# A change to a kernel

A Trainium2 kernel in raw Bass. Each change is traced through the code before it is run; then its result is given, and at the end why.

## The inputs

From the reference program:

~~~python
kernel_name = 'mk_sandwich_d1_jaxref_r8_345f2d'
~~~

The reference program's inputs, by name, type and shape:

~~~text
L0_attn_x: float32 [4, 256, 256]
L0_attn_norm_w: float32 [256]
L0_attn_in_proj_w: float32 [1024, 256]
L0_attn_conv_w: float32 [512, 1, 4]
L0_attn_conv_b: float32 [512]
L0_attn_x_proj_w: float32 [33, 512]
L0_attn_dt_w: float32 [512, 1]
L0_attn_dt_b: float32 [512]
L0_attn_A_log: float32 [512, 16]
L0_attn_D_param: float32 [512]
L0_attn_out_proj_w: float32 [256, 512]
L0_ffn_router_weight: float32 [32, 256]
L0_ffn_e_bias: float32 [32]
L0_ffn_Wg: float32 [32, 176, 256]
L0_ffn_Wu: float32 [32, 176, 256]
L0_ffn_Wd: float32 [32, 256, 176]
L0_ffn_sWg: float32 [352, 256]
L0_ffn_sWu: float32 [352, 256]
L0_ffn_sWd: float32 [256, 352]
~~~

## The kernel

This version passes the check below. Parts that the changes do not touch are left out, as marked.

~~~python
# ... lines 1 to 3 stand in the diff
from concourse import mybir
ALU = mybir.AluOpType
ACT = mybir.ActivationFunctionType
AX = mybir.AxisListType
F32 = mybir.dt.float32
F32R = mybir.dt.float32r
BF16 = mybir.dt.bfloat16
P = 128
BATCH, SEQ, D = 4, 256, 256
TOK = BATCH * SEQ
NT = TOK // P
HALF = 512
NH = TOK // HALF
TPH = NT // NH
KD = D // P
# ... lines 19 to 22 left out
NX = 2 * NS + 1
EPS = 1e-5
E, I, SI = 32, 176, 352
NG, TKG, TOPK = 8, 4, 8
GE = E // NG
SCALE = 2.5
NBS = (SI + P - 1) // P
NBE = E * I // P
assert NBE * P == E * I
NB = NBS + NBE
WB = 2 * KD * P + D
RING = 3
assert NBS == RING
# ... lines 36 to 45 stand in the diff
WARM0, WARM1, WARM2, WARM3 = 6, 8, 5, 6
MARK, NO_SCORE = -3.0e38, 3.0e38
OFF_NW = 0
OFF_CONV = OFF_NW + KD
OFF_CB = OFF_CONV + NQ * KC
OFF_XP = OFF_CB + NQ
OFF_DTW = OFF_XP + NQ * NX
OFF_DTB = OFF_DTW + NQ
OFF_AL = OFF_DTB + NQ
# ... lines 55 to 61 stand in the diff
        def sem(name):
            return ctx.enter_context(nc.semaphore(name))
        x_sb = sb("x_sb", [P, NT, D])
        x1 = sb("x1", [P, NT, D])
        wout = sb("wout", [P, NQ, D])
        par = sb("par", [P, NPAR])
        idn = sb("idn", [P, P])
        eb = sb("eb", [P, E])
        stats = sb("stats", [P, NT, 6])
        mv = sb("mv", [P, NT, 2])
        sd = sb("sd", [P, NT])
        rstd = sb("rstd", [P, NT])
        dv = sb("dv", [P, NT, 2])
        sdv = sb("sdv", [P, NT, 2])
        rdv = sb("rdv", [P, NT, 2])
        a_sb = sb("a_sb", [P, NQ * NS])
        xc = sb("xc", [P, NQ, TOK])
        sz = sb("sz", [P, NQ, TOK])
        ddiag = sb("ddiag", [P, NQ, P])
        selrow = sb("selrow", [NX, P])
        selc = sb("selc", [3 * 2 * NS, NS, P], BF16)
        with ExitStack() as early:
            def sbe(name, shape, dt=F32):
                return early.enter_context(nc.sbuf_tensor(name, shape, dt))
            xn = sbe("xn", [P, NT, D])
            cacc = sbe("cacc", [P, 2, TOK])
            win = sbe("win", [P, KD, 2 * DI])
            gap = 2 * NS // 4 * TOK - (NT * D + 2 * TOK + KD * 2 * DI)
            sbe("gap", [P, gap])
            xnh = sbe("xnh", [P, KD, TOK], F32R)
            xnl = sbe("xnl", [P, KD, TOK], F32R)
            winh = sbe("winh", [P, KD, 2 * DI], F32R)
            winl = sbe("winl", [P, KD, 2 * DI], F32R)
        with ExitStack() as scanning:
            def sbs(name, shape, dt=F32):
                return scanning.enter_context(nc.sbuf_tensor(name, shape, dt))
            bbc = sbs("bbc", [P, NS, TOK])
            xs = sbs("xs", [NX, TOK])
            xdt = sbs("xdt", [P, TOK])
            c3 = sbs("c3", [3 * 2 * NS, TOK], BF16)
            sp_abs = sbs("sp_abs", [P, TOK])
            sp_exp = sbs("sp_exp", [P, TOK])
            sp_w = sbs("sp_w", [P, TOK])
            sp_relu = sbs("sp_relu", [P, TOK])
            dt = sbs("dt", [P, 2, TOK])
            dtu = sbs("dtu", [P, 2, TOK])
            dbu = sbs("dbu", [P, 4, TOK])
            with ExitStack() as splitting:
                cmid = splitting.enter_context(nc.sbuf_tensor("cmid", [2 * NS, TOK], BF16))
                cres = splitting.enter_context(nc.sbuf_tensor("cres", [2 * NS, 2, TOK], F32))
            hs = sbs("hs", [P, 4, TOK])
# ... lines 113 to 129 stand in the diff
        hbuf = sb("hbuf", [P, 2, HALF])
        hh = sb("hh", [P, 2, HALF], F32R)
        hl = sb("hl", [P, 2, HALF], F32R)
        sfc = rt[:, 9, :]
# ... lines 134 to 139 stand in the diff
        s_id = sem("ident_loaded")
# ... lines 141 to 147 stand in the diff
        dve_step = sem("dve_step")
        s_var = sem("variance_ready")
        s_sd = sem("deviation_ready")
        s_x1 = sem("x1_ready")
        s_xn = sem("xn_ready")
        s_tp = sem("transposed")
        s_xnh = sem("xn_high_ready")
# ... lines 155 to 190 left out
        s_tp2 = sem("xf_transposed")
        s_lg = sem("logits_done")
        s_sc = sem("scores_ready")
        s_cmb = sem("combine_ready")
        s_cT = sem("combine_transposed")
        s_rwh = sem("router_weights_high_ready")
        s_rwl = sem("router_weights_low_ready")
# ... lines 198 to 207 stand in the diff
        s_h = sem("h_ready")
        s_hh = sem("h_high_ready")
        s_hl = sem("h_low_ready")
        s_wld = [sem(f"expert_weights_loaded{k}") for k in range(RING)]
        s_wh = sem("w_high_ready")
        s_wl = sem("w_low_ready")
        s_acc = sem("sums_copied")
# ... lines 215 to 220 left out
        def _(sp):
            xt = x.rearrange("b s d -> (b s) d").rearrange("(t p) d -> p t d", p=P)
            def load_x(g):
                sp.dma_start(x_sb[:, g * TPH:(g + 1) * TPH, :], xt[:, g * TPH:(g + 1) * TPH, :]).then_inc(s_x[g], 16)
            def load_w_in(g):
                sp.dma_start(win[:, :, g * DI:(g + 1) * DI], w_in[:, :, g * DI:(g + 1) * DI]).then_inc(s_win[g], 16)
            load_x(0)
            sp.dma_start(idn[:], ident_d).then_inc(s_id, 16)
            sp.dma_start(par[:], params).then_inc(s_par, 16)
# ... lines 230 to 232 left out
            sp.dma_start(selrow[:], sel_row_d).then_inc(s_sel, 16)
            sp.dma_start(selc[:], sel_c_d).then_inc(s_sel, 16)
            sp.dma_start(wout[:], w_out).then_inc(s_wout, 16)
            sp.dma_start(eb[:], e_bias.rearrange("(a e) -> a e", a=1).to_broadcast([P, E])).then_inc(s_wout, 16)
            sp.wait_ge(s_xs, 1)
            sp.dma_start(b_scratch, xs[0:NS, :]).then_inc(s_bw, 16)
            sp.wait_ge(s_bw, 16)
            sp.wait_ge(s_winl, 2)
            for k in range(4):
                if k:
                    sp.wait_ge(s_bbc, 16 * k)
                if k == 2:
                    sp.wait_ge(s_inp, 2 * NQ)
# ... lines 246 to 261 stand in the diff
                sp.dma_start(ot[:, g * TPH:(g + 1) * TPH, :], xn2[:, g * TPH:(g + 1) * TPH, :]).then_inc(s_out, 16)
            sp.wait_ge(s_out, 16 * NH)
        @block.tensor
        def _(pe):
            def keep_warm(n, bank, moving, cols):
                for _ in range(n):
                    nc.tensor.matmul(ps[:, bank, 0:cols], idn[:], moving, start=True, stop=True)
            pe.wait_ge(s_id, 16)
            keep_warm(WARM0, 7, idn[:], P)
            for g in range(NH):
                if g:
                    keep_warm(WARM1, 7, idn[:], P)
                for t in range(g * TPH, (g + 1) * TPH):
                    pe.wait_ge(s_xn, t + 1)
                    for k in range(KD):
                        mm = nc.tensor.transpose(ps[:, 2 * g + k, (t % TPH) * P:(t % TPH + 1) * P],
                                                 xn[:, t, k * P:(k + 1) * P], idn[:])
                mm.then_inc(s_tp, 1)
            keep_warm(WARM1, 7, idn[:], P)
            def in_proj(j):
                slot = IN_SLOT[j]
                rows = slice(j * P, (j + 1) * P)
                for h in range(NH):
                    if j == 0:
                        pe.wait_ge(s_xnl, KD * (h + 1))
                    cols = slice(h * HALF, (h + 1) * HALF)
                    for k in range(KD):
                        for n, (w, r) in enumerate(((winh, xnh), (winh, xnl), (winl, xnh))):
                            mm = nc.tensor.matmul(ps[:, 2 * slot + h, :], w[:, k, rows], r[:, k, cols],
                                                  start=(k == 0 and n == 0), stop=(k == KD - 1 and n == 2))
                mm.then_inc(s_inp, 1)
            def x_proj(j):
                pe.wait_ge(s_xc, j + 1)
                for h in range(NH):
                    mm = nc.tensor.matmul(ps[0:NX, 2 + h, :], par[:, OFF_XP + j * NX:OFF_XP + (j + 1) * NX],
                                          xc[:, j, h * HALF:(h + 1) * HALF], start=(j == 0), stop=(j == NQ - 1))
                mm.then_inc(s_xp, 1)
# ... lines 299 to 314 left out
            for h in range(NH):
                mm = nc.tensor.matmul(ps[:, 2 + h, :], selrow[:], xs[:, h * HALF:(h + 1) * HALF], start=True, stop=True)
            mm.then_inc(s_dtb, 1)
# ... lines 318 to 320 left out
            def c_bcast(n, wait):
                pe.wait_ge(*wait)
                for h in range(NH):
                    lhs = selc[:, n, :] if not in_loop(n) else selc[:, bass.ds(n, 1), :].rearrange("p a b -> p (a b)")
                    mm = nc.tensor.matmul(ps[:, 4 + h, :], lhs, c3[:, h * HALF:(h + 1) * HALF], start=True, stop=True)
                mm.then_inc(s_cb, 1)
            def y_skip(q, piece):
                cols = bass.ds(piece * QUARTER, QUARTER) if in_loop(piece) else slice(piece * QUARTER, (piece + 1) * QUARTER)
                nc.tensor.matmul(pair(3)[:, cols], ddiag[:, q, :], xc[:, q, cols], start=False, stop=False,
                                 skip_group_check=True)
            def y_add(slot, wait, first=False, last=False):
                pe.wait_ge(*wait)
                for h in range(NH):
                    mm = nc.tensor.matmul(ps[:, 6 + h, :], idn[:], hs[:, slot, h * HALF:(h + 1) * HALF],
                                          start=first, stop=last, skip_group_check=True)
                mm.then_inc(s_y, 1)
            pe.wait_ge(s_z, NQ)
            for q in range(NQ):
                for k in range(4):
                    u = NS * q + k
                    c_bcast(k, (s_hc, u) if u else (s_c3, 1))
                    if u == 0:
                        keep_warm(WARM2, 7, xc[:, 0, 0:HALF], HALF)
                    if k == 1 and q:
                        pe.wait_ge(s_yz, q)
                    if u:
                        y_add((k - 1) % 4, (s_hc, u), first=(k == 1), last=(k == 0))
# ... lines 348 to 351 left out
                with pe.Fori(1, 4) as j:
# ... lines 353 to 357 left out
            def out_proj(t, blocks):
                for q in blocks:
                    mm = nc.tensor.matmul(ps[:, t, 0:D], sz[:, q, t * P:(t + 1) * P], wout[:, q, :],
                                          start=(q == 0), stop=(q == NQ - 1))
                return mm
            def y_add_half(h):
                pe.wait_ge(s_hc, NS * NQ + h)
                nc.tensor.matmul(ps[:, 6 + h, :], idn[:], hs[:, 3, h * HALF:(h + 1) * HALF], start=False, stop=True,
# ... lines 366 to 372 left out
            for t in range(1, TPH):
                out_proj(t, range(NQ)).then_inc(s_o, 1)
            y_add_half(1)
            out_proj(TPH, range(NQ - 1))
            pe.wait_ge(s_yz, NQ + 1)
            out_proj(TPH, [NQ - 1]).then_inc(s_o, 1)
            for t in range(TPH + 1, NT):
                out_proj(t, range(NQ)).then_inc(s_o, 1)
            def transpose_xf(g):
                for t in range(g * TPH, (g + 1) * TPH):
                    pe.wait_ge(s_xf, t + 1)
                    for k in range(KD):
                        mm = nc.tensor.transpose(ps[:, 2 * k + g, (t % TPH) * P:(t % TPH + 1) * P],
                                                 xn2[:, t, k * P:(k + 1) * P], idn[:])
                mm.then_inc(s_tp2, 1)
            def logits(h):
                pe.wait_ge(s_xl, KD * (h + 1))
                pe.wait_ge(s_rwl, 1)
                cols = slice(h * HALF, (h + 1) * HALF)
                for k in range(KD):
                    for n, (w, r) in enumerate(((rwh, xfh), (rwh, xfl), (rwl, xfh))):
                        mm = nc.tensor.matmul(ps[0:E, LOGIT_BANK[h], :], w[:, k, :], r[:, k, cols],
                                              start=(k == 0 and n == 0), stop=(k == KD - 1 and n == 2))
                mm.then_inc(s_lg, 1)
# ... lines 397 to 419 stand in the diff
                    pe.wait_ge(s_sg, step - 1)
                for k in range(KD):
# ... lines 422 to 437 stand in the diff
                    mm = three(ps[:, 2 * dblk + half, :], slice(2 * KD * P + dblk * P, 2 * KD * P + (dblk + 1) * P),
                               hh[:, par2, :], hl[:, par2, :], slot, first, last)
                mm.then_inc(s_d, 1)
            def shared_down(i):
                down(i // NBS, i % 2, i % NBS, i + 1, i % NBS == 0, False)
            transpose_xf(0)
            keep_warm(WARM3, 1, idn[:], P)
            pe.wait_ge(s_xl, KD)
            for i in range(LEAD):
# ... lines 447 to 453 stand in the diff
                    transpose_xf(1)
                if i == NBS:
# ... lines 456 to 472 stand in the diff
                    bank, col = SUM_PLACE[t]
                    for k in range(KD):
                        mm = nc.tensor.transpose(ps[:, bank, col + k * P:col + (k + 1) * P],
# ... lines 476 to 491 stand in the diff
        @block.scalar
        def _(act):
            def deviations_x(g):
                ts = slice(g * TPH, (g + 1) * TPH)
                act.wait_ge(s_var, g + 1)
                nc.scalar.activation(sdv[:, ts, :], dv[:, ts, :], ACT.Sqrt).then_inc(s_sd, 1)
            def w_in_high(g):
                act.wait_ge(s_win[g], 16)
                nc.scalar.copy(winh[:, :, g * DI:(g + 1) * DI], win[:, :, g * DI:(g + 1) * DI]).then_inc(s_winh, 1)
            def xn_high(g):
                act.wait_ge(s_tp, g + 1)
                for k in range(KD):
                    nc.scalar.activation(xnh[:, k, g * HALF:(g + 1) * HALF], ps[:, 2 * g + k, :], ACT.Copy,
# ... lines 505 to 512 left out
            def first_tap(j):
                slot = IN_SLOT[j]
# ... lines 515 to 517 left out
                nc.scalar.activation(cacc[:, j % 2, :], pair(slot), ACT.Identity,
# ... lines 519 to 556 left out
            nc.scalar.copy(xs[:], ps[0:NX, 2:4, :].rearrange("p a b -> p (a b)")).then_inc(s_xs, 1)
# ... lines 558 to 561 left out
            nc.scalar.copy(xdt[:], pair(1)).then_inc(s_xdt, 1)
# ... lines 563 to 565 left out
            def decay(q, n, slot, wait):
                act.wait_ge(*wait)
                dst = pair(slot).rearrange("p (b s) -> p b s", b=BATCH)[:, :, 1:SEQ]
                src = dt[:, q % 2, :].rearrange("p (b s) -> p b s", b=BATCH)[:, :, 1:SEQ]
                sc = a_sb[:, bass.ds(n + NS * q, 1)] if in_loop(n) else a_sb[:, NS * q + n:NS * q + n + 1]
                nc.scalar.activation(dst, src, ACT.Exp, scale=sc).then_inc(s_da, 1)
# ... lines 572 to 574 left out
            for q in range(NQ):
# ... lines 576 to 581 left out
                with act.Fori(1, 4) as j:
                    for k in range(4):
                        decay(q, 4 * j + k, k % 2, (s_scan, 4 * j + (NS * q + k - 1)))
            def w_high(slot, wait_load, wait_down):
                act.wait_ge(s_wld[slot], wait_load)
                if wait_down is not None:
                    act.wait_ge(s_d, wait_down)
                nc.scalar.copy(wh[:, slot, :], wraw[:, slot, :]).then_inc(s_wh, 1)
            def deviation(g, s_v, s_dev):
                ts = slice(g * TPH, (g + 1) * TPH)
                act.wait_ge(s_v, g + 1)
                nc.scalar.activation(sd[:, ts], mv[:, ts, 1], ACT.Sqrt).then_inc(s_dev, 1)
            def x_high(g):
                act.wait_ge(s_tp2, g + 1)
                for k in range(KD):
                    nc.scalar.copy(xfh[:, k, g * HALF:(g + 1) * HALF], ps[:, 2 * k + g, :]).then_inc(s_xh, 1)
            def silu_gate(par2, step, first=False):
                act.wait_ge(s_g, step + 1)
                if not first:
                    act.wait_ge(s_h, step - 1)
                nc.scalar.activation(sg[:, par2, :], ps[:, GATE_BANK[par2], :], ACT.Silu).then_inc(s_sg, 1)
            def h_high(par2, step, first=False):
                act.wait_ge(s_h, step + 1)
                if not first:
                    act.wait_ge(s_d, step - 1)
                nc.scalar.copy(hh[:, par2, :], hbuf[:, par2, :]).then_inc(s_hh, 1)
            for b in range(NBS):
                w_high(b, 16, None)
            nc.scalar.copy(rwh[:], par[:, OFF_RW:OFF_RW + KD * E].rearrange("p (k e) -> p k e", k=KD)).then_inc(s_rwh, 1)
# ... lines 611 to 614 left out
            for i in range(LEAD):
# ... lines 616 to 618 left out
                if i == LEAD - 1:
                    w_high(0, 32, NBS + 1)
                if i == NBS - 1:
                    x_high(1)
                h_high(i % 2, i, i < 2)
                if i == NBS - 1:
                    for h in range(NH):
# ... lines 626 to 634 stand in the diff
                    h_high(0, 2 * RING * m + 2 * s)
                    if s + 1 < RING:
                        w_high(s + 1, 16 * m + 16, 2 * RING * m + (2 * (s + 1) - 3))
                    else:
                        w_high(0, 16 * m + 32, 2 * RING * m + (2 * RING - 3))
                    silu_gate(1, 2 * RING * m + (2 * s + 1))
                    h_high(1, 2 * RING * m + (2 * s + 1))
            w_high((NB - 1) % RING, 16 * ((NB - 1) // RING + 1), 2 * (NB - 1) - 3)
            for i in range(2 * TAIL):
                silu_gate(i % 2, 2 * (NB - TAIL) + i)
                h_high(i % 2, 2 * (NB - TAIL) + i)
                if i == TAIL:
                    act.wait_ge(s_d, 2 * NB - TAIL)
                    for k in range(KD):
                        nc.scalar.copy(xc[:, k, 0:HALF], ps[:, 2 * k, :]).then_inc(s_acc, 1)
            deviation(0, s_var4, s_sd4)
            act.wait_ge(s_d, 2 * NB)
            for k in range(KD):
                nc.scalar.copy(xc[:, k, HALF:TOK], ps[:, 2 * k + 1, :]).then_inc(s_acc, 1)
            deviation(1, s_var4, s_sd4)
        @block.gpsimd
        def _(pool):
            for g in range(2):
                rows = slice(g * DI, (g + 1) * DI)
                pool.wait_ge(s_winh, g + 1)
                nc.gpsimd.tensor_tensor(winl[:, :, rows], win[:, :, rows], winh[:, :, rows].bitcast(F32),
                                        ALU.subtract).then_inc(s_winl, 1)
            for t in range(NT):
                pool.wait_ge(s_xn, t + 1)
                nc.gpsimd.tensor_scalar(x1[:, t, :], x_sb[:, t, :], mv[:, t, 0:1], rdv[:, t, 0:1], ALU.subtract,
                                        ALU.mult).then_inc(s_x1, 1)
            def make_dtu(q):
# ... lines 667 to 669 left out
                nc.gpsimd.tensor_tensor(dtu[:, q % 2, :], dt[:, q % 2, :], xc[:, q, :], ALU.mult).then_inc(s_dtu, 1)
            def dbu_unit(q, n, slot, wait):
                if wait is not None:
                    pool.wait_ge(*wait)
                src = bbc[:, bass.ds(n, 1), :].rearrange("p a b -> p (a b)") if in_loop(n) else bbc[:, n, :]
                nc.gpsimd.tensor_tensor(dbu[:, slot, :], dtu[:, q % 2, :], src, ALU.mult).then_inc(s_dbu, 1)
            for q in range(NQ):
# ... lines 677 to 682 left out
                with pool.Fori(1, 4) as j:
# ... lines 684 to 689 left out
            def w_low_pool(slot, b):
                pool.wait_ge(s_wh, b + 1)
                nc.gpsimd.tensor_tensor(wl[:, slot, :], wraw[:, slot, :], wh[:, slot, :].bitcast(F32),
                                        ALU.subtract).then_inc(s_wl, 1)
            for b in range(NBS):
                w_low_pool(b, b)
            pool.wait_ge(s_rwh, 1)
            nc.gpsimd.tensor_tensor(rwl[:], par[:, OFF_RW:OFF_RW + KD * E].rearrange("p (k e) -> p k e", k=KD),
                                    rwh[:].bitcast(F32), ALU.subtract).then_inc(s_rwl, 1)
            def low(par2, step, first):
                pool.wait_ge(s_hh, step + 1)
                if not first:
                    pool.wait_ge(s_d, step - 1)
                nc.gpsimd.tensor_tensor(hl[:, par2, :], hbuf[:, par2, :], hh[:, par2, :].bitcast(F32),
                                        ALU.subtract).then_inc(s_hl, 1)
            for i in range(LEAD):
                if i == LEAD - 1:
                    w_low_pool(0, NBS)
                low(i % 2, i, i < 2)
            with pool.Fori(1, NB // RING) as m:
                for i in range(2 * RING):
                    low(i % 2, 2 * RING * m + i, False)
            for i in range(2 * (NB - TAIL), 2 * NB):
                low(i % 2, i, False)
        @block.vector
        def _(dve):
            count = [0]
            def after(ins):
                count[0] += 1
                ins.then_inc(dve_step, 1)
                dve.wait_ge(dve_step, count[0])
            def moments(src, g, s_ready):
                for t in range(g * TPH, (g + 1) * TPH):
                    last = nc.vector.bn_stats(stats[:, t, :], src(t))
                after(last)
                for t in range(g * TPH, (g + 1) * TPH):
                    last = nc.vector.bn_aggr(mv[:, t, :], stats[:, t, :])
                after(last)
                ts = slice(g * TPH, (g + 1) * TPH)
# ... lines 729 to 735 left out
            def both_norms(g):
# ... lines 737 to 745 left out
                nc.vector.scalar_tensor_tensor(out=dv[:, ts, 1], in0=dv[:, ts, 0], scalar=EPS, in1=mv[:, ts, 1],
                                               op0=ALU.mult, op1=ALU.add).then_inc(s_var, 1)
                dve.wait_ge(s_sd, g + 1)
                after(nc.vector.reciprocal(rdv[:, ts, :], sdv[:, ts, :]))
                for t in range(g * TPH, (g + 1) * TPH):
                    nc.vector.tensor_scalar(xn[:, t, :], x_sb[:, t, :], mv[:, t, 0:1], rdv[:, t, 1:2], ALU.subtract,
                                            ALU.mult).then_inc(s_xn, 1)
            def xn_low(g):
                dve.wait_ge(s_par, 16)
                for k in range(KD):
                    cols, nw = slice(g * HALF, (g + 1) * HALF), par[:, OFF_NW + k:OFF_NW + k + 1]
                    dve.wait_ge(s_xnh, KD * g + k + 1)
                    nc.vector.scalar_tensor_tensor(out=xnl[:, k, cols], in0=ps[:, 2 * g + k, :], scalar=nw,
                                                   in1=xnh[:, k, cols].bitcast(F32), op0=ALU.mult,
                                                   op1=ALU.subtract).then_inc(s_xnl, 1)
# ... lines 761 to 767 left out
            for j in range(NQ):
                slot = IN_SLOT[j]
# ... lines 770 to 781 left out
            nc.vector.tensor_scalar(a_sb[:], a_sb[:], -1.0, None, ALU.mult).then_inc(s_a, 1)
# ... lines 783 to 788 left out
            def correction(q):
                dve.wait_ge(act_sp, 5 * q + 3)
                nc.vector.scalar_tensor_tensor(out=sp_exp[:], in0=sp_w[:], scalar=1.0, in1=sp_exp[:],
                                               op0=ALU.subtract, op1=ALU.subtract).then_inc(s_cor, 1)
            def corrected(q):
                dve.wait_ge(act_sp, 5 * q + 4)
                dve.wait_ge(s_cor, 2 * q + 1)
                nc.vector.tensor_tensor(sp_relu[:], sp_relu[:], sp_exp[:], ALU.subtract).then_inc(s_cor, 1)
# ... lines 797 to 803 left out
            def scan(slot2, slot4, u, wait_y):
                dve.wait_ge(s_da, u + 1)
                first = not wait_y and u == 0
                dve.wait_ge(s_dbu0 if first else s_dbu, 1 if first else u)
                if wait_y:
                    dve.wait_ge(s_y, u - 3)
                nc.vector.tensor_tensor_scan(hs[:, slot4, :], pair(slot2), dbu[:, slot4, :], 0.0,
                                             ALU.mult, ALU.add).then_inc(s_scan, 1)
            def times_c(slot4, u1):
                dve.wait_ge(s_scan, u1)
                dve.wait_ge(s_cb, u1)
                nc.vector.tensor_tensor(hs[:, slot4, :], hs[:, slot4, :], pair(2), ALU.mult).then_inc(s_hc, 1)
            def gate_y(q):
                dve.wait_ge(s_y, NS * (q + 1))
                nc.vector.tensor_tensor(sz[:, q, :], pair(3), sz[:, q, :], ALU.mult).then_inc(s_yz, 1)
# ... lines 819 to 822 left out
            nc.vector.tensor_tensor(dtu[:, 0, :], dt[:, 0, :], xc[:, 0, :], ALU.mult).then_inc(s_dtu, 1)
            dve.wait_ge(s_z, 2)
            dve.wait_ge(s_xdt, 1)
            nc.vector.memset(ps[:, 0:4, :].rearrange("p a (b s) -> p (a b) s", s=SEQ)[:, :, 0:1], 0.0).then_inc(s_zero, 1)
            dve.wait_ge(s_bbc, 16)
            dve.wait_ge(s_dtu, 1)
            nc.vector.tensor_tensor(dbu[:, 0, :], dtu[:, 0, :], bbc[:, 0, :], ALU.mult).then_inc(s_dbu0, 1)
            dve.wait_ge(s_c3, 1)
            for q in range(NQ):
# ... lines 832 to 843 left out
                with dve.Fori(2, 4) as j:
# ... lines 845 to 847 left out
            for h in range(NH):
                cols = slice(h * HALF, (h + 1) * HALF)
                dve.wait_ge(s_scan, NS * NQ)
                dve.wait_ge(s_cb, NS * NQ)
                nc.vector.tensor_tensor(hs[:, 3, cols], hs[:, 3, cols], ps[:, 4 + h, :], ALU.mult).then_inc(s_hc, 1)
            def gate_last(h):
                cols = slice(h * HALF, (h + 1) * HALF)
                dve.wait_ge(s_y, NS * NQ + h)
                nc.vector.tensor_tensor(sz[:, NQ - 1, cols], ps[:, 6 + h, :], sz[:, NQ - 1, cols],
                                        ALU.mult).then_inc(s_yz, 1)
            gate_last(0)
            def resid(t):
                dve.wait_ge(s_o, t + 1)
                return nc.vector.tensor_tensor(x1[:, t, :], ps[:, t, 0:D], x1[:, t, :], ALU.add)
            def aggregate(g, s_ready):
                for t in range(g * TPH, (g + 1) * TPH):
                    last = nc.vector.bn_aggr(mv[:, t, :], stats[:, t, :])
                after(last)
                ts = slice(g * TPH, (g + 1) * TPH)
                nc.vector.tensor_scalar(mv[:, ts, 1], mv[:, ts, 1], EPS, None, ALU.add).then_inc(s_ready, 1)
            def norm_sum(g):
                inverse(g, s_sd2)
                for t in range(g * TPH, (g + 1) * TPH):
                    last = normed(x1[:, t, :], x1[:, t, :], t)
                return last
            def norm_x2(g):
                inverse(g, s_sd3)
                for t in range(g * TPH, (g + 1) * TPH):
                    normed(xn2[:, t, :], x2[:, t, :], t).then_inc(s_xf, 1)
            def make_x2(g):
                for t in range(g * TPH, (g + 1) * TPH):
                    last = nc.vector.tensor_tensor(x2[:, t, :], x_sb[:, t, :], x1[:, t, :], ALU.add)
                return last
            def x_low(g):
                for k in range(KD):
                    cols = slice(g * HALF, (g + 1) * HALF)
                    dve.wait_ge(s_xh, KD * g + k + 1)
                    nc.vector.tensor_tensor(xfl[:, k, cols], ps[:, 2 * k + g, :], xfh[:, k, cols].bitcast(F32),
                                            ALU.subtract).then_inc(s_xl, 1)
            def w_low(slot, wait_high):
                dve.wait_ge(s_wh, wait_high)
                nc.vector.tensor_tensor(wl[:, slot, :], wraw[:, slot, :], wh[:, slot, :].bitcast(F32),
                                        ALU.subtract).then_inc(s_wl, 1)
            def shared_step(par2, step):
                dve.wait_ge(s_sg, step + 1)
# ... lines 893 to 899 stand in the diff
                last = nc.vector.bn_stats(stats[:, t, :], x1[:, t, :])
            after(last)
            aggregate(0, s_var2)
            gate_last(1)
            after(norm_sum(0))
            after(make_x2(0))
            moments(lambda t: x2[:, t, :], 0, s_var3)
            norm_x2(0)
            for t in range(TPH, NT):
# ... lines 909 to 913 left out
            shared_step(0, 0)
            after(make_x2(1))
            moments(lambda t: x2[:, t, :], 1, s_var3)
            norm_x2(1)
            shared_step(1, 1)
            shared_step(0, 2)
            x_low(1)
            def r3(a):
# ... lines 922 to 928 stand in the diff
            after(nc.vector.tensor_tensor(r3(sfc), r3(scores), ebb, ALU.add))
            shared_step(1, 3)
            W = NT * NG
            def v(slot, part):
                return rt[:, slot, part * W:(part + 1) * W].rearrange("p (t g) -> p t g", t=NT)
            def pairs(part):
                return rt[:, 1, 2 * part * W:2 * (part + 1) * W].rearrange("p (t g e) -> p t g e", t=NT, g=NG)
            even, odd = r4(sfc)[:, :, :, 0:GE:2], r4(sfc)[:, :, :, 1:GE:2]
# ... lines 937 to 942 left out
            after(nc.vector.tensor_tensor(v(3, 0), v(2, 0), v(2, 3), ALU.add))
            for t in range(NT):
                last = nc.vector.max(rt[:, 5, t * NG:(t + 1) * NG], v(3, 0)[:, t, :])
            after(last)
            after(nc.vector.memset(rt[:, 5, 0:NT * NG].rearrange("p (t g) -> p t g", t=NT)[:, :, TKG:NG], NO_SCORE))
            for t in range(NT):
                last = nc.vector.match_replace(out=v(3, 1)[:, t, :], in_to_replace=rt[:, 5, t * NG:(t + 1) * NG],
# ... lines 950 to 999 stand in the diff
            for g in range(NH):
                dve.wait_ge(s_tp3, TPH * (g + 1))
                moments(sums, g, s_var4)
                inverse(g, s_sd4)
                for t in range(g * TPH, (g + 1) * TPH):
                    last = normed(x1[:, t, :], sums(t), t)
                after(last)
                for t in range(g * TPH, (g + 1) * TPH):
                    nc.vector.tensor_tensor(xn2[:, t, :], x2[:, t, :], x1[:, t, :], ALU.add).then_inc(s_fin, 1)
def in_loop(n):
    return not isinstance(n, int)
def kernel(**inputs):
    import concourse.bacc as bacc
    import ml_dtypes
    from concourse.bass_utils import run_bass_kernel_spmd as run
    def a(name):
        return np.asarray(inputs["L0_" + name])
    def rows(m, n):
        return m.reshape(n, P, -1).transpose(1, 0, 2)
    params = np.concatenate([
        rows(a("attn_norm_w"), KD).reshape(P, -1),
        rows(a("attn_conv_w").reshape(DI, KC), NQ).reshape(P, -1),
        rows(a("attn_conv_b"), NQ).reshape(P, -1),
        rows(a("attn_x_proj_w").T, NQ).reshape(P, -1),
        rows(a("attn_dt_w"), NQ).reshape(P, -1),
        rows(a("attn_dt_b"), NQ).reshape(P, -1),
        rows(a("attn_A_log"), NQ).reshape(P, -1),
        rows(a("attn_D_param"), NQ).reshape(P, -1),
        rows(a("ffn_router_weight").T, KD).reshape(P, -1),
    ], axis=1)
    pad = np.zeros((NB * P - E * I - SI, D), np.float32)
    def blocks(routed, shared):
        return np.concatenate([shared, pad, routed]).reshape(NB, P, D)
    def stationary(w):
        return w.reshape(NB, P, KD, P).transpose(0, 3, 2, 1).reshape(NB, P, KD * P)
    gate = stationary(blocks(a("ffn_Wg").reshape(E * I, D), a("ffn_sWg")))
    up = stationary(blocks(a("ffn_Wu").reshape(E * I, D), a("ffn_sWu")))
    down = blocks(a("ffn_Wd").transpose(0, 2, 1).reshape(E * I, D), a("ffn_sWd").T)
    sel_row = np.zeros((NX, P), np.float32)
    sel_row[NX - 1] = 1
# ... lines 1040 to 1049 stand in the diff
        "params": params,
        "w_out": rows(a("attn_out_proj_w").T, NQ),
        "e_bias": a("ffn_e_bias"),
        "w_moe": np.concatenate([gate, up, down], axis=2),
# ... lines 1054 to 1060 stand in the diff
    aps = [nc.dram_tensor(n, v.shape, mybir.dt.from_np(v.dtype), kind="ExternalInput").ap() for n, v in arrays.items()]
    aps.append(nc.dram_tensor("out", (BATCH, SEQ, D), F32, kind="ExternalOutput").ap())
    build(nc, *aps)
    return run(nc, [arrays], core_ids=[0]).results[0]["out"]
~~~

## The check

Each version is built for the chip and then run in the instruction-level simulator with its race detector on. The run must end, and the outputs must be finite and agree with the reference within bounds. A version can fail by a data race, a semaphore race, a deadlock, NaN or inf, wrong values, a read of memory that it has not written, or a refusal by the build. The simulator fills memory that was never written with NaN and refuses most reads of bytes that still belong to an earlier tile.

## Change 1, to the kernel above

~~~diff
--- before.py
+++ after.py
@@ -1,3 +1,4 @@
+import math
 from contextlib import ExitStack
 import concourse.bass as bass
 import numpy as np
@@ -36,10 +37,14 @@
 LEAD = NH * NBS
 TAIL = NB % RING
 assert TAIL == 2
-CW = 3 * E
-GATE_BANK, UP_BANK, CW_BANK = (4, 7), 5, 6
+GROUP = math.gcd(I, P)
+GPE, GPB = I // GROUP, P // GROUP
+FIRST_E = 4
+assert FIRST_E * GPE >= RING * GPB
+GATE_BANK, UP_BANK = (4, 7), (5, 6)
+ROUTER_BANK = UP_BANK[1]
 SUM_PLACE = [(0, 0), (0, D), (2, 0), (2, D), (4, 0), (5, 0), (6, 0), (7, 0)]
-LOGIT_BANK = (6, 1)
+LOGIT_BANK = (ROUTER_BANK, 1)
 IN_ORDER = (0, 1, 2, 4, 3, 5, 6, 7)
 IN_SLOT = (2, 3, 0, 2, 1, 0, 3, 2)
 QUARTER = TOK // 4
@@ -55,7 +60,7 @@
 OFF_DP = OFF_AL + NQ * NS
 OFF_RW = OFF_DP + NQ
 NPAR = OFF_RW + KD * E
-def build(nc, x, w_in, params, w_out, e_bias, w_moe, ident_d, sel_row_d, sel_c_d, sel_cw_d, out):
+def build(nc, x, w_in, params, w_out, e_bias, w_moe, ident_d, sel_row_d, sel_c_d, out):
     with ExitStack() as ctx:
         def sb(name, shape, dt=F32):
             return ctx.enter_context(nc.sbuf_tensor(name, shape, dt))
@@ -113,17 +118,15 @@
         wraw = sb("wraw", [P, RING, WB])
         wh = sb("wh", [P, RING, WB], F32R)
         wl = sb("wl", [P, RING, WB], F32R)
-        selcw = sb("selcw", [CW, NBE, P], BF16)
+        cwrow = sb("cwrow", [P, RING, TOK])
         xn2 = sb("xn2", [P, NT, D])
         x2 = sb("x2", [P, NT, D])
         xfh = sb("xfh", [P, KD, TOK], F32R)
         xfl = sb("xfl", [P, KD, TOK], F32R)
-        cw3 = sb("cw3", [CW, TOK], BF16)
+        cwT = sb("cwT", [P, NH, P])
         scoresT = sb("scoresT", [E, TOK])
         rwh = sb("rwh", [P, KD, E], F32R)
         rwl = sb("rwl", [P, KD, E], F32R)
-        cwb = sb("cwb", [P, 2, NT * E], BF16)
-        cwp = sb("cwp", [P, NT, 3, E])
         rt = sb("rt", [P, 10, NT * E])
         sg = sb("sg", [P, 2, HALF])
         m1 = sb("m1", [P, 2, HALF])
@@ -134,6 +137,7 @@
         ps = ctx.enter_context(nc.psum_tensor("ps", [P, 8, HALF], F32))
         def pair(k):
             return ps[:, 2 * k:2 * k + 2, :].rearrange("p a b -> p (a b)")
+        cw_scratch = nc.dram_tensor("cw_scratch", [E * GPE, TOK], F32, kind="Internal").ap()
         b_scratch = nc.dram_tensor("b_scratch", [NS, TOK], F32, kind="Internal").ap()
         s_x = [sem(f"x_loaded{g}") for g in range(NH)]
         s_par = sem("params_loaded")
@@ -141,7 +145,8 @@
         s_win = [sem(f"w_in_loaded{g}") for g in range(2)]
         s_wout = sem("w_out_loaded")
         s_sel = sem("selectors_loaded")
-        s_selcw = sem("cw_selector_loaded")
+        s_cws = sem("cw_stored")
+        s_cwl = [sem(f"cw_rows_loaded{k}") for k in range(RING)]
         s_bw = sem("b_rows_stored")
         s_bbc = sem("b_broadcast")
         s_out = sem("out_stored")
@@ -198,10 +203,9 @@
         s_scT = sem("scores_transposed")
         s_xh = sem("xf_high_ready")
         s_xl = sem("xf_low_ready")
-        s_cw3 = sem("combine_parts_ready")
+        s_cwT = sem("combine_copied")
         s_g = sem("gate_done")
         s_u = sem("up_done")
-        s_c = sem("cw_broadcast_done")
         s_d = sem("down_done")
         s_sg = sem("silu_gate_ready")
         s_m1 = sem("gated_ready")
@@ -246,16 +250,39 @@
                 src = b_scratch[4 * k:4 * k + 4, :].rearrange("(a n) t -> a n t", a=1).to_broadcast([P, 4, TOK])
                 sp.dma_start(bbc[:, 4 * k:4 * k + 4, :], src).then_inc(s_bbc, 16)
             sp.wait_ge(s_dbu, NS * NQ - 1)
-            sp.dma_start(selcw[:], sel_cw_d).then_inc(s_selcw, 16)
             for b in range(RING):
                 sp.dma_start(wraw[:, b, :], w_moe[b]).then_inc(s_wld[b], 16)
-            with sp.Fori(1, NB // RING) as m:
+            def load_weights(slot, b):
+                sp.wait_ge(s_wl, b + (1 - RING))
+                src = w_moe[bass.ds(b, 1), :, :].rearrange("p a w -> p (a w)") if in_loop(b) else w_moe[b]
+                sp.dma_start(wraw[:, slot, :], src).then_inc(s_wld[slot], 16)
+            def load_cw(slot, b):
+                groups = bass.ds(GPB * b + -GPB * NBS, GPB) if in_loop(b) else slice(GPB * (b - NBS), GPB * (b - NBS + 1))
+                src = cw_scratch[groups, :].rearrange("g (a t) -> g a t", a=1).to_broadcast([GPB, GROUP, TOK])
+                sp.dma_start(cwrow[:, slot, :], src).then_inc(s_cwl[slot], 16)
+            for b in range(NBS, NBS + RING):
+                load_weights(b % RING, b)
+                if b == NBS:
+                    sp.wait_ge(s_cwT, 1)
+                    cw_out = cw_scratch.rearrange("(e k) (t c) -> t e k c", k=GPE, t=TPH)
+                    for experts in (slice(0, FIRST_E), slice(FIRST_E, E)):
+                        n = experts.stop - experts.start
+                        for t in range(TPH):
+                            src = cwT[t * E + experts.start:t * E + experts.stop, :, :]
+                            src = src.rearrange("e (a h) p -> e a (h p)", a=1).to_broadcast([n, GPE, NH * P])
+                            sp.dma_start(cw_out[t, experts], src).then_inc(s_cws, 16)
+                    sp.wait_ge(s_cws, 16 * TPH)
+                load_cw(b % RING, b)
+            sp.wait_ge(s_cws, 16 * 2 * TPH)
+            with sp.Fori(2, NB // RING) as m:
                 for s in range(RING):
-                    sp.wait_ge(s_wl, RING * m + (s - RING + 1))
-                    sp.dma_start(wraw[:, s, :], w_moe[bass.ds(RING * m + s, 1), :, :].rearrange("a p w -> p (a w)")).then_inc(s_wld[s], 16)
+                    load_weights(s, RING * m + s)
+                    sp.wait_ge(s_h, 2 * RING * m + 2 * (s + 1 - RING))
+                    load_cw(s, RING * m + s)
             for b in range(NB - TAIL, NB):
-                sp.wait_ge(s_wl, b - RING + 1)
-                sp.dma_start(wraw[:, b % RING, :], w_moe[b]).then_inc(s_wld[b % RING], 16)
+                load_weights(b % RING, b)
+                sp.wait_ge(s_h, 2 * (b + 1 - RING))
+                load_cw(b % RING, b)
             ot = out.rearrange("b s d -> (b s) d").rearrange("(t p) d -> p t d", p=P)
             for g in range(NH):
                 sp.wait_ge(s_fin, TPH * (g + 1))
@@ -397,23 +424,20 @@
             def transpose_scores():
                 pe.wait_ge(s_sc, NH)
                 for t in range(NT):
-                    mm = nc.tensor.transpose(ps[:, CW_BANK, t * E:(t + 1) * E], scoresT[:, t * P:(t + 1) * P],
+                    mm = nc.tensor.transpose(ps[:, ROUTER_BANK, t * E:(t + 1) * E], scoresT[:, t * P:(t + 1) * P],
                                              idn[0:E, 0:E])
                 mm.then_inc(s_scT, 1)
-            def transpose_combine(h):
+            def transpose_combine():
                 pe.wait_ge(s_cmb, 1)
-                if h:
-                    pe.wait_ge(s_cw3, h)
-                for t in range(h * TPH, (h + 1) * TPH):
-                    mm = nc.tensor.transpose(ps[0:CW, CW_BANK, (t % TPH) * P:(t % TPH + 1) * P],
-                                             cwp[:, t, :, :].rearrange("p a e -> p (a e)"), idn[:])
+                for h in range(NH):
+                    mm = nc.tensor.transpose(ps[:, ROUTER_BANK, h * P:(h + 1) * P], rt[:, 0, h * P:(h + 1) * P], idn[:])
                 mm.then_inc(s_cT, 1)
             def three(dst, w_cols, rhs_h, rhs_l, slot, start, stop):
                 for n, (w, r) in enumerate(((wh, rhs_h), (wh, rhs_l), (wl, rhs_h))):
                     mm = nc.tensor.matmul(dst, w[:, slot, w_cols], r, start=(start and n == 0), stop=(stop and n == 2),
                                           skip_group_check=True)
                 return mm
-            def gate_up(half, par2, slot, b, step, first):
+            def gate_up(half, par2, slot, b, step, up_bank, up_wait, first=False):
                 cols = slice(half * HALF, (half + 1) * HALF)
                 pe.wait_ge(s_wl, b + 1)
                 if not first:
@@ -422,16 +446,14 @@
                     mm = three(ps[:, GATE_BANK[par2], :], slice(k * P, (k + 1) * P), xfh[:, k, cols], xfl[:, k, cols],
                                slot, k == 0, k == KD - 1)
                 mm.then_inc(s_g, 1)
-                if not (first and step == 0):
-                    pe.wait_ge(s_h, step)
+                if up_wait is not None:
+                    pe.wait_ge(*up_wait)
                 for k in range(KD):
-                    mm = three(ps[:, UP_BANK, :], slice((KD + k) * P, (KD + k + 1) * P), xfh[:, k, cols],
+                    mm = three(ps[:, up_bank, :], slice((KD + k) * P, (KD + k + 1) * P), xfh[:, k, cols],
                                xfl[:, k, cols], slot, k == 0, k == KD - 1)
                 mm.then_inc(s_u, 1)
-            def weigh(half, b):
-                lhs = selcw[:, bass.ds(b - NBS, 1), :].rearrange("p a b -> p (a b)") if in_loop(b) else selcw[:, b - NBS, :]
-                nc.tensor.matmul(ps[:, CW_BANK, :], lhs, cw3[:, half * HALF:(half + 1) * HALF],
-                                 start=True, stop=True).then_inc(s_c, 1)
+            def routed_gate_up(half, slot, b, step):
+                gate_up(half, half, slot, b, step, UP_BANK[half], (s_h, step - 1))
             def down(half, par2, slot, steps, first, last):
                 pe.wait_ge(s_hl, steps)
                 for dblk in range(KD):
@@ -447,7 +469,7 @@
                 if i == NBS:
                     logits(1)
                     shared_down(i - 1)
-                gate_up(i // NBS, i % 2, i % NBS, i % NBS, i, i < 2)
+                gate_up(i // NBS, i % 2, i % NBS, i % NBS, i, UP_BANK[0], (s_h, i) if i else None, i < 2)
                 if i == 0:
                     logits(0)
                 if i == NBS - 1:
@@ -456,17 +478,14 @@
                     transpose_scores()
                 if i and i != NBS:
                     shared_down(i - 1)
-            gate_up(0, 0, 0, NBS, LEAD, False)
-            for h in range(NH):
-                transpose_combine(h)
-            pe.wait_ge(s_cw3, NH)
-            pe.wait_ge(s_selcw, 16)
+            gate_up(0, 0, 0, NBS, LEAD, UP_BANK[0], (s_h, LEAD))
+            transpose_combine()
+            pe.wait_ge(s_cwT, 1)
             with pe.Fori(1, NB // RING) as m:
                 for i in range(2 * RING):
                     prev, nxt = (i - 1) % (2 * RING), i + 1
-                    weigh(i % 2, RING * m + i // 2)
                     down(prev % 2, prev % 2, prev // 2, 2 * RING * m + i, False, False)
-                    gate_up(nxt % 2, nxt % 2, nxt // 2 % RING, RING * m + nxt // 2, 2 * RING * m + nxt, False)
+                    routed_gate_up(nxt % 2, nxt // 2 % RING, RING * m + nxt // 2, 2 * RING * m + nxt)
             def transpose_sums(h):
                 pe.wait_ge(s_acc, KD * (h + 1))
                 for t in range(h * TPH, (h + 1) * TPH):
@@ -476,16 +495,12 @@
                                                  xc[:, k, t * P:(t + 1) * P], idn[:])
                     mm.then_inc(s_tp3, 1)
             first_step = 2 * (NB - TAIL)
-            for i in range(2 * TAIL):
+            down(1, 1, (NB - TAIL - 1) % RING, first_step, False, False)
+            for i in range(1, 2 * TAIL):
                 b = NB - TAIL + i % TAIL
-                if i:
-                    gate_up(i // TAIL, i % 2, b % RING, b, first_step + i, False)
-                weigh(i // TAIL, b)
-                if i == 0:
-                    down(1, 1, (b - 1) % RING, first_step, False, False)
-                else:
-                    down((i - 1) // TAIL, (i - 1) % 2, (NB - TAIL + (i - 1) % TAIL) % RING, first_step + i, False,
-                         (i - 1) % TAIL == TAIL - 1)
+                gate_up(i // TAIL, i % 2, b % RING, b, first_step + i, UP_BANK[i % 2], (s_h, first_step + i - 1))
+                down((i - 1) // TAIL, (i - 1) % 2, (NB - TAIL + (i - 1) % TAIL) % RING, first_step + i, False,
+                     (i - 1) % TAIL == TAIL - 1)
             transpose_sums(0)
             down(1, 1, (NB - 1) % RING, 2 * NB, False, True)
             transpose_sums(1)
@@ -626,9 +641,8 @@
                         act.wait_ge(s_lg, h + 1)
                         nc.scalar.activation(scoresT[:, h * HALF:(h + 1) * HALF], ps[0:E, LOGIT_BANK[h], :],
                                              ACT.Sigmoid).then_inc(s_sc, 1)
-            for h in range(NH):
-                act.wait_ge(s_cT, h + 1)
-                nc.scalar.copy(cw3[:, h * HALF:(h + 1) * HALF], ps[0:CW, CW_BANK, :]).then_inc(s_cw3, 1)
+            act.wait_ge(s_cT, 1)
+            nc.scalar.copy(cwT[:], ps[:, ROUTER_BANK, 0:NH * P].rearrange("p (h t) -> p h t", h=NH)).then_inc(s_cwT, 1)
             with act.Fori(1, NB // RING) as m:
                 for s in range(RING):
                     silu_gate(0, 2 * RING * m + 2 * s)
@@ -893,7 +907,7 @@
                 dve.wait_ge(s_u, step + 1)
                 if step >= 2:
                     dve.wait_ge(s_hl, step - 1)
-                nc.vector.tensor_tensor(hbuf[:, par2, :], ps[:, UP_BANK, :], sg[:, par2, :], ALU.mult).then_inc(s_h, 1)
+                nc.vector.tensor_tensor(hbuf[:, par2, :], ps[:, UP_BANK[0], :], sg[:, par2, :], ALU.mult).then_inc(s_h, 1)
             dve.wait_ge(s_x1, NT)
             for t in range(TPH):
                 after(resid(t))
@@ -922,7 +936,7 @@
                 return a.rearrange("p (t e) -> p t e", t=NT)
             def r4(a):
                 return a.rearrange("p (t g e) -> p t g e", t=NT, g=NG)
-            scores = ps[:, CW_BANK, 0:NT * E]
+            scores = ps[:, ROUTER_BANK, 0:NT * E]
             dve.wait_ge(s_wout, 32)
             dve.wait_ge(s_scT, 1)
             ebb = eb[:].rearrange("p (a e) -> p a e", a=1).to_broadcast([P, NT, E])
@@ -950,50 +964,48 @@
                                                in_values=v(3, 0)[:, t, :], imm_value=MARK)
             after(last)
             after(nc.vector.tensor_scalar(v(2, 0), v(3, 1), MARK, None, ALU.is_equal))
+            shared_step(0, 4)
             gm = rt[:, 2, 0:W].rearrange("p (t g e) -> p t g e", t=NT, e=1).to_broadcast([P, NT, NG, GE])
             after(nc.vector.tensor_tensor(r4(rt[:, 4, :]), r4(sfc), gm, ALU.mult))
             after(nc.vector.tensor_scalar(rt[:, 4, :], rt[:, 4, :], 0.0, None, ALU.add))
             for t in range(NT):
                 last = nc.vector.max(rt[:, 5, t * TOPK:(t + 1) * TOPK], rt[:, 4, t * E:(t + 1) * E])
-            shared_step(0, 4)
             after(last)
             for t in range(NT):
                 last = nc.vector.match_replace(out=rt[:, 6, t * E:(t + 1) * E],
                                                in_to_replace=rt[:, 5, t * TOPK:(t + 1) * TOPK],
                                                in_values=rt[:, 4, t * E:(t + 1) * E], imm_value=MARK)
             after(last)
+            shared_step(1, 5)
             after(nc.vector.scalar_tensor_tensor(out=rt[:, 7, :], in0=rt[:, 6, :], scalar=MARK, in1=scores,
                                                  op0=ALU.is_equal, op1=ALU.mult))
             after(nc.vector.tensor_reduce(rt[:, 5, 0:NT], r3(rt[:, 7, :]), AX.X, ALU.add))
             after(nc.vector.tensor_scalar(rt[:, 5, 0:NT], rt[:, 5, 0:NT], 1e-20, None, ALU.add))
             after(nc.vector.reciprocal(rt[:, 5, NT:2 * NT], rt[:, 5, 0:NT]))
             inv = rt[:, 5, NT:2 * NT].rearrange("p (t e) -> p t e", e=1).to_broadcast([P, NT, E])
-            after(nc.vector.scalar_tensor_tensor(out=r3(rt[:, 0, :]), in0=r3(rt[:, 7, :]), scalar=SCALE, in1=inv,
-                                                 op0=ALU.mult, op1=ALU.mult))
-            after(nc.vector.tensor_copy(cwb[:, 0, :], rt[:, 0, :]))
-            after(nc.vector.tensor_tensor(rt[:, 1, :], rt[:, 0, :], cwb[:, 0, :], ALU.subtract))
-            nc.vector.tensor_copy(cwp[:, :, 0, :], r3(cwb[:, 0, :]))
-            after(nc.vector.tensor_copy(cwb[:, 1, :], rt[:, 1, :]))
-            nc.vector.tensor_copy(cwp[:, :, 1, :], r3(cwb[:, 1, :]))
-            nc.vector.tensor_tensor(cwp[:, :, 2, :], r3(rt[:, 1, :]), r3(cwb[:, 1, :]), ALU.subtract).then_inc(s_cmb, 1)
-            shared_step(1, 5)
-            def routed_step(par2, step):
+            nc.vector.scalar_tensor_tensor(out=r3(rt[:, 0, :]), in0=r3(rt[:, 7, :]), scalar=SCALE, in1=inv,
+                                           op0=ALU.mult, op1=ALU.mult).then_inc(s_cmb, 1)
+            def routed_step(half, par2, slot, step, loads):
                 dve.wait_ge(s_sg, step + 1)
                 dve.wait_ge(s_u, step + 1)
                 dve.wait_ge(s_h, step - 1)
-                nc.vector.tensor_tensor(m1[:, par2, :], ps[:, UP_BANK, :], sg[:, par2, :], ALU.mult).then_inc(s_m1, 1)
+                up_bank = UP_BANK[par2]
+                nc.vector.tensor_tensor(m1[:, par2, :], ps[:, up_bank, :], sg[:, par2, :], ALU.mult).then_inc(s_m1, 1)
                 dve.wait_ge(s_m1, step + (1 - LEAD))
-                dve.wait_ge(s_c, step + (1 - LEAD))
+                dve.wait_ge(s_cwl[slot], loads)
                 dve.wait_ge(s_hl, step - 1)
-                nc.vector.tensor_tensor(hbuf[:, par2, :], ps[:, CW_BANK, :], m1[:, par2, :], ALU.mult).then_inc(s_h, 1)
+                weights = cwrow[:, slot, :].rearrange("p (t h c) -> p h t c", t=TPH, h=NH)[:, half, :, :]
+                nc.vector.tensor_tensor(hbuf[:, par2, :].rearrange("p (t c) -> p t c", t=TPH), weights,
+                                        m1[:, par2, :].rearrange("p (t c) -> p t c", t=TPH), ALU.mult).then_inc(s_h, 1)
             with dve.Fori(1, NB // RING) as m:
                 for s in range(RING):
-                    routed_step(0, 2 * RING * m + 2 * s)
+                    routed_step(0, 0, s, 2 * RING * m + 2 * s, 16 * m)
                     w_low((s + 1) % RING, RING * m + (s + 2))
-                    routed_step(1, 2 * RING * m + (2 * s + 1))
+                    routed_step(1, 1, s, 2 * RING * m + (2 * s + 1), 16 * m)
             w_low((NB - 1) % RING, NB)
-            for i in range(2 * (NB - TAIL), 2 * NB):
-                routed_step(i % 2, i)
+            for i in range(2 * TAIL):
+                b = NB - TAIL + i % TAIL
+                routed_step(i // TAIL, i % 2, b % RING, 2 * (NB - TAIL) + i, 16 * (b // RING))
             def sums(t):
                 bank, col = SUM_PLACE[t]
                 return ps[:, bank, col:col + D]
@@ -1040,10 +1052,6 @@
     sel_c = np.zeros((3, 2 * NS, NS, P), ml_dtypes.bfloat16)
     for n in range(NS):
         sel_c[:, NS + n, n] = 1
-    sel_cw = np.zeros((CW, NBE * P), ml_dtypes.bfloat16)
-    for e in range(E):
-        for part in range(3):
-            sel_cw[part * E + e, e * I:(e + 1) * I] = 1
     arrays = {
         "x": a("attn_x"),
         "w_in": rows(a("attn_in_proj_w").T, KD),
@@ -1054,7 +1062,6 @@
         "ident": np.eye(P, dtype=np.float32),
         "sel_row": sel_row,
         "sel_c": sel_c.reshape(3 * 2 * NS, NS, P),
-        "sel_cw": sel_cw.reshape(CW, NBE, P),
     }
     arrays = {n: np.ascontiguousarray(v) for n, v in arrays.items()}
     nc = bacc.Bacc("TRN2", target_bir_lowering=False, num_devices=1)
~~~

### Trace

1. The diff, hunk by hunk.
 - Constants: GROUP = gcd(176,128) = 16, GPE = 11, GPB = 8, FIRST_E = 4. UP_BANK is now (5, 6) and ROUTER_BANK is 6.
 - `build` loses `sel_cw_d`.
 - Buffers: selcw, cw3, cwb and cwp go; cwrow [P,3,1024] and cwT [P,2,128] arrive. DRAM gains cw_scratch [352,1024].
 - Semaphores: s_selcw, s_cw3 and s_c go; s_cws, s_cwl[3] and s_cwT arrive.
 - SP: load_weights, eight stores of the combine weights, and load_cw, with the loop starting at 2.
 - PE: one transpose_combine, no weigh, two alternating up banks.
 - ACT: one copy to cwT.
 - DVE: shared steps 4 and 5 move, the bf16 split goes, and routed_step reads cwrow.
 - Host: sel_cw is removed.

2. Does the layout agree end to end? The transpose of `rt[:, 0, h*P:(h+1)*P]` puts (tl*32+e) on the partitions and p on the columns, so cwT[tl*32+e, h, p] is the weight of token h*512+tl*128+p. The store view `"(e k) (t c) -> t e k c"` has t=4 and c=256, so column tl*256+h*128+p receives it, in 11 copies per expert. The read `"p (t h c) -> p h t c"` at half h yields (tl, c), which matches hbuf column tl*128+c. For block b the groups are 8(b-3) to 8(b-3)+7, each repeated 16 times: row r of the block is global row 128(b-3)+r, and its expert is row//176 = group//11. The last block, 46, takes groups 344..351 of 352. Values and bounds close.

3. Space. Per partition the removed buffers are 11264+2048+1024+3072 = 17408 bytes; the added ones are 12288+1024 = 13312. The total shrinks. cwrow is written only after s_cwT, long after the scan.

4. PSUM bank 6. Logits(0) and the score transposes use it, and DVE reads `scores` last in an `after(...)` before the instruction that increments s_cmb. transpose_combine waits for s_cmb 1, ACT copies after s_cT 1, and PE waits for s_cwT 1 before the loop. The first up matmul into bank 6 is step 7, inside the loop. The transposes only overwrite, so leftover written-bits do not matter. Closed by `pe.wait_ge(s_cwT, 1)`.

5. Up banks. Step 6 uses bank 5 after s_h >= 6. Step 7 uses bank 6 with s_h >= 6. Step 8 uses bank 5 with s_h >= 7, and the seventh s_h increment is step 6, whose m1 was complete by `dve.wait_ge(s_m1, step + (1 - LEAD))`. The last trip, m=14 with i=5, issues step 90, block 45, half 0. The tail issues 91 (block 46, half 0, bank 6), 92 (block 45, half 1, bank 5) and 93. In the tail DVE uses `i // TAIL` as half and `i % 2` as parity, the same mapping. Down for step 89 comes first with slot (45-1)%3 = 2. Consistent.

6. Can SP's early stop deadlock? It loads block 3 after s_wl >= 1, then waits for s_cwT. That needs s_cmb, which needs shared steps 4 and 5, which need blocks 0..2 only. PE's step 6 before transpose_combine needs s_wl >= 4 (block 3, already issued) and s_h >= 6. Shared step 5 stands before s_cmb. ACT's w_high(0, 32, 4) needs s_d 4, available. No cycle. Blocks 4 and 5 are issued afterwards, and PE waits for them at steps 8 and 10.

7. Reuse of cwrow. For block 6, SP waits for s_h >= 2*6+2*(1-3) = 8, so steps 6 and 7 are finished. For block 44 it waits for 84, and block 41 ends with step 83. For block 45 it waits for 86. Each s_cwl[slot] has one load in flight, since the next waits on s_h and s_h follows DVE's wait on the previous load: 16*m, with 16 at m=1 and 16*15 = 240 for the tail. Closed.

8. Shapes of DMA operands. `"p a w -> p (a w)"` on [1,128,WB] gives [1, 128*WB] against [128, WB], and load_cw gives [8,16,1024] against [128,1024]. Element counts and row-major order agree, and the SBUF side is indexed by partition in dim 0. The Trainium skill does not say that the two sides need equal shapes; a builder refusal is only a residual risk.

9. The stores. Two expert slices times four t give eight DMAs, each `.then_inc(s_cws, 16)`, with nothing between them, so s_cws can reach 128. Only after all eight comes `sp.wait_ge(s_cws, 16 * TPH)`, a wait for 64. Which increments meet it? The intention is that the first four (experts 0..3) do, so that load_cw(0, 3) may read rows 0..7. But all eight are in flight on one semaphore. The Trainium skill's DMA page says that completion is not FIFO per issuing engine, and that a threshold below the full total can be passed by a later DMA's engine completions while an earlier one is still unfinished. The later four, with 28 experts each, may contribute partial counts towards 64.

10. Is there another order that saves it? The earlier s_bbc sequence waits for 16*k before issuing load k+1; here no wait stands between the two slices. The only full wait, `sp.wait_ge(s_cws, 16 * 2 * TPH)`, comes after load_cw for blocks 3, 4 and 5. Those three read rows 0..23, written by the first slice. s_cwT orders only the source cwT. So the wait for 64 is ambiguous, and consequently the DRAM reads are not properly ordered after the stores of rows 0..43.

11. Remaining places. Both slices write disjoint rows. The DVE multiply has SBUF inputs starting at partition 0, which is legal. rt[:,0,:] is read by PE after s_cmb and not rewritten. These are clean.

12. Weighing. The ambiguous wait on s_cws exists on every schedule and is met at the wait itself, before the dependent read of cw_scratch. The data race on cw_scratch is its consequence, so it ranks second; a refusal over DMA shapes ranks third. The forecast is a semaphore race on s_cws at the threshold 64.

Verdict before the run: it fails with a semaphore race (chance of passing: 12 in 100).

### Result

The version failed with a semaphore race.

~~~text
SemaphoreRace: SP (I-90) waits for semaphore $108 cw_stored >= 64, which can be met by SP (I-81) (incremented it to 16), SP (I-82) (incremented it to 32), SP (I-83) (incremented it to 48), SP (I-84) (incremented it to 64) and also by SP (I-85) (incremented it to 80), SP (I-86) (incremented it to 96), SP (I-87) (incremented it to 112), SP (I-88) (incremented it to 128): on hardware the wait may pass after either.
~~~

## Trying a fix

Step 9 found this fault: `sp.wait_ge(s_cws, 16 * TPH)` is the wait at I-90 for 64, I-81 to I-84 are the stores of experts 0..3, and I-85 to I-88 those of the rest. A repair must count each slice on its own semaphore.

~~~diff
--- before.py
+++ after.py
@@ -146,5 +146,5 @@
         s_wout = sem("w_out_loaded")
         s_sel = sem("selectors_loaded")
-        s_cws = sem("cw_stored")
+        s_cws = [sem(f"cw_stored{k}") for k in range(2)]
         s_cwl = [sem(f"cw_rows_loaded{k}") for k in range(RING)]
         s_bw = sem("b_rows_stored")
@@ -266,13 +266,13 @@
                     sp.wait_ge(s_cwT, 1)
                     cw_out = cw_scratch.rearrange("(e k) (t c) -> t e k c", k=GPE, t=TPH)
-                    for experts in (slice(0, FIRST_E), slice(FIRST_E, E)):
+                    for part, experts in enumerate((slice(0, FIRST_E), slice(FIRST_E, E))):
                         n = experts.stop - experts.start
                         for t in range(TPH):
                             src = cwT[t * E + experts.start:t * E + experts.stop, :, :]
                             src = src.rearrange("e (a h) p -> e a (h p)", a=1).to_broadcast([n, GPE, NH * P])
-                            sp.dma_start(cw_out[t, experts], src).then_inc(s_cws, 16)
-                    sp.wait_ge(s_cws, 16 * TPH)
+                            sp.dma_start(cw_out[t, experts], src).then_inc(s_cws[part], 16)
+                    sp.wait_ge(s_cws[0], 16 * TPH)
                 load_cw(b % RING, b)
-            sp.wait_ge(s_cws, 16 * 2 * TPH)
+            sp.wait_ge(s_cws[1], 16 * TPH)
             with sp.Fori(2, NB // RING) as m:
                 for s in range(RING):
~~~

Each semaphore now receives four increments of 16, and each wait asks for all 64. The first covers rows 0..43, and blocks 3 to 5 read only rows 0..23; the second precedes every later read. One more semaphore is taken, with the reported number at 108 of the 256 on the core, of which some are reserved. The remaining risk is a fault that the early stop hid, in the routed loop or the reuse of `cwrow`; the printed waits there hold on recount. Chance of passing: 88 in 100.

The patched version passed the check.

The pass confirms that two counts of four stores each remove the reported race. The patched version was not run on a chip. It cures the fault and keeps the early loads of blocks 3 to 5, giving up only one more semaphore. "A repair must count each slice on its own semaphore" is too strong: a full wait before the second slice would also do, at the price of the overlap. The number 108 names a semaphore; it counts none.

## Why change 1 failed

The rule that decides the case is that, where a wait counts DMAs' increments, a DMA's increment which it did not count is safe only when it is ordered after the wait or after the increments that the wait counted. The second slice's stores are ordered after neither: SP issues them before the wait and with no wait after the first slice's, and the Trainium skill's DMA page says that completion is not FIFO per issuing engine. Before the change no such store existed: the combine weights stayed on chip in `cw3`, ordered by `s_cw3`.

A chip could be harmed too (not run): partial counts from the second slice can fill 64 while a first-slice store is unfinished. `load_cw` for the first routed blocks could then read stale rows of `cw_scratch`.

The trace in hindsight. Step 9 decided it, and step 10 supplied the absence of a wait between the slices and the rows at stake: blocks 3, 4 and 5 read rows 0 to 23, inside the 44 rows of the first slice. Recounted, these hold: 16 * 8 = 128, 16 * 4 = 64, removed bytes 17408, added 13312, and thresholds 8, 84 and 86 for blocks 6, 44 and 45. The doubt in step 8 about DMA shapes was settled by the failing run already, since that version was built before it was simulated. The data race ranked second in step 12 was not reported in either run, and the patched version orders the reads concerned after their stores.

To carry over. When a change issues several DMAs on one semaphore and then waits for less than their full total, check whether later DMAs already in flight can fill that count; a group of SP's DMAs awaited separately needs its own semaphore or a wait before the next group is issued.
